# A change to a kernel

A Trainium2 kernel in raw Bass. Each change is traced through the code before it is run; then its result is given, and at the end why.

## The inputs

The reference program's inputs, by name, type and shape:

~~~text
x: float32 [32, 128, 128]
itok_B_0_2: int32 [32]
itok_B_0_7: int32 [32]
fside_BxSxS_0: float32 [32, 128, 128]
itok_B_0_5: int32 [32]
L0_cond_W1: float32 [128, 32]
L0_cond_b1: float32 [32]
L0_cond_v: float32 [32]
L1_cond_weight: float32 [8, 128, 128]
L1_cond_bias: float32 [8, 128]
L2_cond_wi: float32 [5, 128, 512]
L2_cond_wo: float32 [5, 512, 128]
L2_cond_swi: float32 [2, 128, 512]
L2_cond_swo: float32 [2, 512, 128]
L2_cond_g1: float32 [384, 128]
L2_cond_g2: float32 [128, 3]
L3_cond_braak_embed: float32 [6, 128]
~~~

## The kernel

This version passes the check below. Parts that the changes do not touch are left out, as marked.

~~~python
from contextlib import ExitStack
import concourse.bass as bass
from concourse import mybir
F32 = mybir.dt.float32
F32R = mybir.dt.float32r
BF16 = mybir.dt.bfloat16
I32 = mybir.dt.int32
ALU = mybir.AluOpType
ACT = mybir.ActivationFunctionType
AX = mybir.AxisListType.X
GS = 4
NEG = -1e30
class Group:
    def __init__(self, number, slot, turn):
        self.n, self.p, self.turn = number, slot, turn
        self.first = isinstance(number, int) and number == 0
        self.fresh = isinstance(turn, int) and turn == 0
def fixed(n):
    return Group(n, n % 2, n // 2)
def looped(i, off):
    return Group(i * 2 + off, off % 2, i + off // 2)
def build(nc, x, tok_mask, tok_subj, side, tok_stage, w1, b1, v, subj_w, subj_b, wi, wo, swi, swo, g1, g2, embed, out):
    B, S, D = x.shape
    A = w1.shape[1]
    NSUB = subj_w.shape[0]
    NEXP, _, F = wi.shape
    NSTAGE = embed.shape[0]
    NSH = swi.shape[0]
    FC = F // 128
    NG = B // GS
    EX = 1 + NSH
    CH = EX * FC
    NH = 3
    N = GS * S
    assert S == 128 and D == 128 and GS * A == 128 and NG % 2 == 0 and N == 512
    with ExitStack() as ctx:
        def sb(name, shape, dt=F32):
            return ctx.enter_context(nc.sbuf_tensor(name, shape, dt))
        def sem(name):
            return ctx.enter_context(nc.semaphore(name))
# ... lines 41 to 43 left out
        identb = sb("identb", [128, 128], BF16)
        ones = sb("ones", [128, 128])
        masks = sb("masks", [128, NEXP, S], BF16)
        toks = sb("toks", [1, 3, B], I32)
        tokb = sb("tokb", [128, 2, B], I32)
        tokf = sb("tokf", [128, 2, B])
        row_i = sb("row_i", [128, 1], I32)
        row = sb("row", [128, 1])
        is0 = sb("is0", [128, B])
        is1 = sb("is1", [128, B])
        up = sb("up", [128, 1])
        down = sb("down", [128, 1])
        cnt = sb("cnt", [128, B])
# ... lines 57 to 68 stand in the diff
        swi_h = sb("swi_h", [128, NSH, F], F32R)
        swi_l = sb("swi_l", [128, NSH, F], F32R)
        swo_in = sb("swo_in", [128, NSH, FC, D])
        swo_h = sb("swo_h", [128, NSH, FC, D], F32R)
        swo_l = sb("swo_l", [128, NSH, FC, D], F32R)
        g1_sb = sb("g1_sb", [128, EX, D])
        g2_sb = sb("g2_sb", [128, EX])
        x_in = [sb(f"x_in{p}", [128, GS, D]) for p in range(2)]
        mask_in = [sb(f"mask_in{p}", [128, GS, S], BF16) for p in range(2)]
        wsub = [sb(f"wsub{p}", [128, GS, D]) for p in range(2)]
        wi_in = [sb(f"wi_in{p}", [128, GS, F]) for p in range(2)]
        wo_in = [sb(f"wo_in{p}", [128, GS, FC, D]) for p in range(2)]
        side_in = [sb(f"side_in{p}", [128, GS, D]) for p in range(2)]
        emb_in = [sb(f"emb_in{p}", [128, GS, S]) for p in range(2)]
        x2t = [sb(f"x2t{p}", [128, GS, S]) for p in range(2)]
# ... lines 84 to 91 stand in the diff
        rec1 = sb("rec1", [128, GS])
        p1 = sb("p1", [128, GS, S])
        pn = sb("pn", [128, GS, S])
        pnt = sb("pnt", [128, GS, S])
# ... lines 96 to 107 left out
        x3t = sb("x3t", [128, GS, S])
# ... lines 109 to 123 left out
        ld_tok = sems("ld_tok", 3)
        ld_tokb, ld_w1, ld_rows, ld_subj, ld_bias, ld_swi, ld_swo, ld_gate = (
            sem(n) for n in ("ld_tokb", "ld_w1", "ld_rows", "ld_subj", "ld_bias", "ld_swi", "ld_swo",
                             "ld_gate"))
# ... lines 128 to 141 stand in the diff
        h_ps, h_sb, hl_sb, hid_used, eo_sb = (sem(n) for n in ("h_ps", "h_sb", "hl_sb", "hid_used", "eo_sb"))
        g1_ps, gprod_sb, g2_ps, gnmax_sb, gsh_sb, gexp_sb, gsum_sb, grec_sb, gw_sb, x3_sb = (
            sem(n) for n in ("g1_ps", "gprod_sb", "g2_ps", "gnmax_sb", "gsh_sb", "gexp_sb", "gsum_sb", "grec_sb",
                             "gw_sb", "x3_sb"))
        kt_ps, kt_sb, qt_sb, x3n_ps, x3n_sb, at_ps, nmax2_sb, p2_sb, rec2_sb, p2t_ps, p2t_sb, pv_ps, out_rdy = (
            sem(n) for n in ("kt_ps", "kt_sb", "qt_sb", "x3n_ps", "x3n_sb", "at_ps", "nmax2_sb", "p2_sb", "rec2_sb",
                             "p2t_ps", "p2t_sb", "pv_ps", "out_rdy"))
        def flat(t):
            return t[:].rearrange("p b s -> p (b s)")
        def acc_of(g, e):
            return ab[(EX * g.p + e) % 2]
        ALL = slice(0, GS)
        def one(b):
            return slice(b, b + 1)
        def count(samples):
            return samples.stop - samples.start
        def picks(eng, g, row, entries):
            return [eng.value_load(toks[0:1, row, bass.ds(g.n * GS + b, 1)], min_val=0, max_val=entries - 1)
                    for b in range(GS)]
        def front_bank(g):
            return kb if isinstance(g.n, int) and g.n == 1 else fb
        def back_bank(g, b):
            return (fb, hb[0], hb[1], hb[2])[b] if isinstance(g.n, int) and g.n == NG - 1 else kb
        def pipeline(eng, front, step, back, peeled=0):
            front(fixed(0))
            step(None, fixed(0), fixed(1))
            with eng.Fori(0, (NG - 2 - peeled) // 2) as i:
                for u in range(2):
# ... lines 170 to 176 left out
        def _(sp):
            def load_x(g):
                sp.dma_start(x_in[g.p][:], x[bass.ds(g.n * GS, GS)].rearrange("b s d -> s b d")).then_inc(ld_x[g.p], 16)
            def load_mask(g, kinds):
                for b in range(GS):
                    sp.dma_start(mask_in[g.p][:, b, :], masks[:, bass.ds(kinds[b], 1), :]).then_inc(ld_mask[g.p], 16)
            def load_front(g):
                kinds = picks(sp, g, 0, NEXP)
# ... lines 185 to 192 stand in the diff
                    sp.dma_start(wi_in[g.p][:, b, :],
                                 wi[bass.ds(kinds[b], 1)].rearrange("o d f -> d (o f)")).then_inc(ld_wi[g.p], 16)
                for b in range(GS):
                    sp.dma_start(wo_in[g.p][:, b, :, :],
                                 wo[bass.ds(kinds[b], 1)].rearrange("o (c f) d -> f (o c) d", c=FC)).then_inc(ld_wo[g.p], 16)
            def load_side(g):
                if not g.fresh or not isinstance(g.n, int):
                    sp.wait_ge(h_ps, CH * g.n + 1)
                sp.dma_start(side_in[g.p][:],
                             side[bass.ds(g.n * GS, GS)].rearrange("b s d -> s b d")).then_inc(ld_side[g.p], 16)
            def store(g, b, count):
# ... lines 204 to 221 stand in the diff
                load_side(gm)
                if gf is not None and not (isinstance(gf.n, int) and gf.n == NG - 1):
                    load_front(Group(gf.n + 1, 1 - gf.p, gf.turn + gf.p))
                if gb_ is not None:
                    sp.wait_ge(out_rdy, GS * (gb_.n + 1))
# ... lines 227 to 234 left out
        def _(pool):
# ... lines 236 to 239 left out
            pool.wait_ge(pool_set, 4)
            nc.gpsimd.affine_select(out=ident[:], in_=ident[:], compare_op=ALU.not_equal, fill=1.0, base=0,
                                    pattern=[[-1, 128]], channel_multiplier=1).then_inc(ident_set, 1)
            nc.gpsimd.affine_select(out=masks[:, 0, :], in_=masks[:, 0, :], compare_op=ALU.is_ge, fill=NEG, base=0,
                                    pattern=[[-1, S]], channel_multiplier=1).then_inc(masks_set, 1)
            nc.gpsimd.affine_select(out=masks[:, 1, :], in_=masks[:, 1, :], compare_op=ALU.is_ge, fill=NEG, base=0,
                                    pattern=[[1, S]], channel_multiplier=-1).then_inc(masks_set, 1)
# ... lines 247 to 259 stand in the diff
                stages = picks(pool, g, 2, NSTAGE)
                for b in range(GS):
                    pool.dma_start(emb_in[g.p][:, b, :],
                                   embed[bass.ds(stages[b], 1)].to_broadcast([128, S])).then_inc(ld_emb[g.p], 16)
            def split_x2(g):
                pool.wait_ge(x2h_sb, g.n + 1)
                if not g.fresh:
                    pool.wait_ge(h_ps, CH * (g.n - 1))
                nc.gpsimd.tensor_tensor(x2l[g.p][:], flat(x2t[g.p]), x2h[g.p][:].bitcast(F32),
                                        ALU.subtract).then_inc(x2l_sb, 1)
            def query(g, samples=ALL):
                pool.wait_ge(x3_sb, EX * (GS * g.n + samples.stop))
                pool.wait_ge(ld_emb[g.p], 16 * GS * (g.turn + 1))
                nc.gpsimd.tensor_tensor(qt[:, samples, :], x3t[:, samples, :], emb_in[g.p][:, samples, :],
                                        ALU.add).then_inc(qt_sb, count(samples))
            def step(gb_, gm, gf):
                if gf is not None and not gf.fresh:
                    load_wsub(gf)
# ... lines 278 to 310 stand in the diff
                    nc.scalar.activation(p1[:, b, :], front_bank(g)[:, b, :], ACT.Exp, bias=nmax1[:, b:b + 1],
                                         accum_out=sum1[:, b:b + 1]).then_inc(p1_sb, 1)
            def copy_pnt(g):
                act.wait_ge(pnt_ps, g.n + 1)
                nc.scalar.copy(flat(pnt), flat(front_bank(g))).then_inc(pnt_sb, 1)
            def copy_x1(g):
                act.wait_ge(x1_ps, g.n + 1)
                nc.scalar.copy(flat(x1t), flat(front_bank(g))).then_inc(x1_sb, 1)
            def split_x2(g):
                act.wait_ge(x2_sb, g.n + 1)
                if not g.fresh:
                    act.wait_ge(h_ps, CH * (g.n - 1))
                nc.scalar.activation(x2h[g.p][:], flat(x2t[g.p]), ACT.Identity).then_inc(x2h_sb, 1)
# ... lines 324 to 343 left out
            def exp2(g, samples=ALL):
                act.wait_ge(nmax2_sb, GS * g.n + samples.stop)
# ... lines 346 to 348 left out
            def copy_p2t(g, samples=ALL):
                act.wait_ge(p2t_ps, GS * g.n + samples.stop)
                nc.scalar.copy(p2t[:, samples, :], back_bank(g, samples.start)[:, samples, :]
# ... lines 352 to 373 stand in the diff
                    if c % FC == 2 and c > FC:
                        expert_out(gm, c // FC - 1)
                    if gb_ is not None:
# ... lines 377 to 381 left out
                        if c == 7:
                            exp2(gb_)
# ... lines 384 to 397 stand in the diff
                        if c == 7:
                            copy_x1(gf)
                        if c == 9:
                            split_x2(gf)
                expert_out(gm, EX - 1)
            def back(g):
                copy_kt(g)
                gate(g)
# ... lines 406 to 413 stand in the diff
                copy_p2t(g, one(3))
# ... lines 415 to 450 stand in the diff
                nc.vector.tensor_scalar(cnt[:], is0[:], up[:, 0:1], float(S - 1), ALU.mult, ALU.add).then_inc(cnt_set, 1)
                dve.wait_ge(cnt_set, 5)
                nc.vector.scalar_tensor_tensor(out=cnt[:], in0=is1[:], scalar=down[:, 0:1], in1=cnt[:],
                                               op0=ALU.mult, op1=ALU.add).then_inc(cnt_set, 1)
            def subjects():
                for n in range(2):
                    dve.wait_ge(subj_ps, n + 1)
                    half = slice(n * NSUB // 2, (n + 1) * NSUB // 2)
                    nc.vector.tensor_tensor(subj_t[:, half, :], hb[n][:],
                                            ident[:].rearrange("p (o s) -> p o s", o=1).to_broadcast([128, GS, S]),
# ... lines 461 to 466 stand in the diff
            def norm1(g):
                dve.wait_ge(p1_sb, GS * (g.n + 1))
                nc.vector.tensor_tensor(den1[:], sum1[:], cnt[:, bass.ds(g.n * GS, GS)], ALU.mult).then_inc(den1_sb, 1)
                dve.wait_ge(den1_sb, g.n + 1)
                nc.vector.reciprocal(rec1[:], den1[:]).then_inc(rec1_sb, 1)
                dve.wait_ge(rec1_sb, g.n + 1)
# ... lines 473 to 475 left out
            def add_bias(g):
                dve.wait_ge(x2_ps, g.n + 1)
                if not g.fresh:
                    dve.wait_ge(x3_sb, EX * GS * (g.n - 1))
                nc.vector.tensor_tensor(x2t[g.p][:], front_bank(g)[:],
                                        bias[:, bass.ds(g.n * GS, GS)].rearrange("p (b o) -> p b o", o=1)
                                        .to_broadcast([128, GS, S]), ALU.add).then_inc(x2_sb, 1)
# ... lines 483 to 487 left out
            def gate1(g):
                dve.wait_ge(g1_ps, g.n + 1)
                nc.vector.scalar_tensor_tensor(
                    out=gprod[:], in0=gb[:, 0, 0:GS].rearrange("p (b o) -> p b o", o=1).to_broadcast([128, GS, EX]),
                    scalar=0.0, in1=g2_sb[:].rearrange("p (o e) -> p o e", o=1).to_broadcast([128, GS, EX]),
                    op0=ALU.max, op1=ALU.mult).then_inc(gprod_sb, 1)
            def gate2(g):
                dve.wait_ge(g2_ps, g.n + 1)
                logits = gb[:, 1, 0:GS * EX].rearrange("p (b e) -> p b e", e=EX)
                nc.vector.tensor_reduce(gnmax[:], logits, AX, ALU.max, negate=True).then_inc(gnmax_sb, 1)
                dve.wait_ge(gnmax_sb, g.n + 1)
                nc.vector.tensor_tensor(gsh[:], logits, gnmax[:].rearrange("p (b o) -> p b o", o=1)
                                        .to_broadcast([128, GS, EX]), ALU.add).then_inc(gsh_sb, 1)
            def gate3(g, mixed=True):
                dve.wait_ge(gexp_sb, g.n + 1)
                nc.vector.tensor_reduce(gsum[:], gexp[:], AX, ALU.add).then_inc(gsum_sb, 1)
                dve.wait_ge(gsum_sb, g.n + 1)
                nc.vector.reciprocal(grec[:], gsum[:]).then_inc(grec_sb, 1)
                dve.wait_ge(grec_sb, g.n + 1)
                nc.vector.tensor_tensor(gw[:], gexp[:], grec[:].rearrange("p (b o) -> p b o", o=1)
                                        .to_broadcast([128, GS, EX]), ALU.mult).then_inc(gw_sb, 1)
                dve.wait_ge(gw_sb, g.n + 1)
                if not mixed:
                    return
                for e in range(EX):
                    for b in range(GS):
                        mix(g, b, e, EX * GS * g.n + GS * (e - 1) + b + 1)
            def mix(g, b, e, before):
                if e:
                    dve.wait_ge(x3_sb, before)
                nc.vector.scalar_tensor_tensor(out=x3t[:, b, :], in0=eo[:, e, b, :], scalar=gw[:, b, e:e + 1],
                                               in1=(x3t if e else x2t[g.p])[:, b, :], op0=ALU.mult,
                                               op1=ALU.add).then_inc(x3_sb, 1)
# ... lines 521 to 524 left out
            def norm2(g, samples=ALL):
                dve.wait_ge(p2_sb, GS * g.n + samples.stop)
                nc.vector.reciprocal(rec2[:, samples], sum2[:, samples]).then_inc(rec2_sb, count(samples))
            def result(g, samples=ALL):
                dve.wait_ge(pv_ps, GS * g.n + samples.stop)
                dve.wait_ge(x3n_sb, g.n + 1)
                dve.wait_ge(rec2_sb, GS * g.n + samples.stop)
                for b in range(samples.start, samples.stop):
                    nc.vector.scalar_tensor_tensor(out=out_sb[:, bass.ds(g.n * GS + b, 1), :],
                                                   in0=back_bank(g, b)[:, b, :], scalar=rec2[:, b:b + 1],
# ... lines 535 to 552 stand in the diff
                        hidden_low(gm, c)
                    if gb_ is not None:
                        if c == 1:
# ... lines 556 to 565 stand in the diff
                    if gb_ is not None:
                        if c == 2:
                            gate3(gb_)
                        if c == 6:
# ... lines 570 to 597 stand in the diff
            pipeline(dve, front, step, back)
        @block.tensor
        def _(pe):
            def columns():
                pe.wait_ge(rows_set, 1)
                pe.wait_ge(pool_set, 4)
# ... lines 604 to 606 left out
            def subjects():
                pe.wait_ge(ld_subj, 16)
                for n in range(NSUB):
                    t = nc.tensor.transpose(hb[n // GS][:, n % GS, :], subj_in[:, n, :], ident[:])
                    if n % GS == GS - 1:
                        t.then_inc(subj_ps, 1)
                pe.wait_ge(onehot_set, 1)
                pe.wait_ge(ld_bias, 16)
                pe.wait_ge(cols_set, 1)
                nc.tensor.matmul(gb[:, 0, 0:B], bias_rows[:], onehot[:], start=True, stop=True).then_inc(bias_ps, 1)
            def x_turn(g):
                pe.wait_ge(ld_x[g.p], 16 * (g.turn + 1))
                if not g.fresh:
                    pe.wait_ge(x2_sb, g.n)
                for b in range(GS):
# ... lines 622 to 638 stand in the diff
                    t = nc.tensor.transpose(front_bank(g)[:, b, :], pn[:, b, :], ident[:])
                t.then_inc(pnt_ps, 1)
            def pooled(g):
                pe.wait_ge(pnt_sb, g.n + 1)
                for b in range(GS):
                    m = nc.tensor.matmul(front_bank(g)[:, b, :], x_in[g.p][:, b, :], pnt[:, b, :], start=True, stop=True)
                m.then_inc(x1_ps, 1)
# ... lines 646 to 651 left out
            def hid(g, c):
                e, k = c // FC, c % FC
                cols = slice(k * 128, (k + 1) * 128)
# ... lines 655 to 707 left out
            def key_turn(g):
                pe.wait_ge(ld_side[g.p], 16 * (g.turn + 1))
                for b in range(GS):
                    t = nc.tensor.transpose(kb[:, b, :], side_in[g.p][:, b, :], ident[:])
                t.then_inc(kt_ps, 1)
            def x3_turn(g, samples=ALL):
                pe.wait_ge(x3_sb, EX * (GS * g.n + samples.stop))
                pe.wait_ge(kt_sb, g.n + 1)
                for b in range(samples.start, samples.stop):
                    t = nc.tensor.transpose(kb[:, b, :], x3t[:, b, :], ident[:])
                t.then_inc(x3n_ps, count(samples))
            def scores2(g, samples=ALL):
                pe.wait_ge(qt_sb, GS * g.n + samples.stop)
                if back_bank(g, 0) is kb:
                    pe.wait_ge(x3n_sb, g.n + 1)
                for b in range(samples.start, samples.stop):
                    m = nc.tensor.matmul(back_bank(g, b)[:, b, :], qt[:, b, :], kt[:, b, :], start=True, stop=True)
                m.then_inc(at_ps, count(samples))
            def p2_turn(g, samples=ALL):
                pe.wait_ge(p2_sb, GS * g.n + samples.stop)
                for b in range(samples.start, samples.stop):
                    t = nc.tensor.transpose(back_bank(g, b)[:, b, :], p2[:, b, :], ident[:])
                t.then_inc(p2t_ps, count(samples))
            def attend(g, samples=ALL):
                pe.wait_ge(p2t_sb, GS * g.n + samples.stop)
                for b in range(samples.start, samples.stop):
                    m = nc.tensor.matmul(back_bank(g, b)[:, b, :], p2t[:, b, :], side_in[g.p][:, b, :],
                                         start=True, stop=True)
                m.then_inc(pv_ps, count(samples))
            def front(g):
                h = fixed(1)
# ... lines 739 to 759 stand in the diff
                for c in range(CH + 2):
                    if c == CH and gb_ is not None:
                        attend(gb_)
# ... lines 763 to 766 left out
                    if gb_ is not None:
# ... lines 768 to 774 left out
                        if c == 6:
                            scores2(gb_)
                        if c == 8:
# ... lines 778 to 790 stand in the diff
                        if c == 7:
                            pooled(gf)
                        if c == 8:
                            subject(gf)
            def back(g):
                pe.wait_ge(out_rdy, GS * g.n)
# ... lines 797 to 809 stand in the diff
        "L2_cond_g2", "L3_cond_braak_embed"]
def kernel(**inputs):
# ... lines 812 to 823 left out
~~~

## The check

Each version is built for the chip and then run in the instruction-level simulator with its race detector on. The run must end, and the outputs must be finite and agree with the reference within bounds. A version can fail by a data race, a semaphore race, a deadlock, NaN or inf, wrong values, a read of memory that it has not written, or a refusal by the build. The simulator fills memory that was never written with NaN and refuses most reads of bytes that still belong to an earlier tile.

## Change 1, to the kernel above

~~~diff
--- before.py
+++ after.py
@@ -57,12 +57,18 @@
         onehot = sb("onehot", [NSUB, B])
         bias_rows = sb("bias_rows", [NSUB, D])
         bias = sb("bias", [128, B])
-        w1p = sb("w1p", [128, GS, 128])
         w1_in = sb("w1_in", [128, A])
         rows_in = sb("rows_in", [1, 2, A])
         rows_rep = sb("rows_rep", [1, 2, GS, A])
         cols = sb("cols", [128, 2])
-        vp = sb("vp", [128, GS, 128])
+        w1_h = sb("w1_h", [128, GS, A], F32R)
+        w1_l = sb("w1_l", [128, GS, A], F32R)
+        is_lo = sb("is_lo", [128, 1])
+        v_h = sb("v_h", [128, 1], F32R)
+        v_neg = sb("v_neg", [128, 1])
+        vs = sb("vs", [128, 128], F32R)
+        kind0 = sb("kind0", [128, S], BF16)
+        kind1 = sb("kind1", [128, S], BF16)
         subj_in = sb("subj_in", [128, NSUB, D])
         subj_t = sb("subj_t", [128, NSUB, D])
         swi_in = sb("swi_in", [128, NSH, F])
@@ -84,8 +90,10 @@
         x2h = [sb(f"x2h{p}", [128, N], F32R) for p in range(2)]
         x2l = [sb(f"x2l{p}", [128, N], F32R) for p in range(2)]
         out_sb = sb("out_sb", [128, B, D])
-        xt = sb("xt", [128, GS, S])
-        th = sb("th", [128, S])
+        xt_h = sb("xt_h", [128, N], F32R)
+        xt_l = sb("xt_l", [128, N], F32R)
+        th = sb("th", [128, N])
+        ths = sb("ths", [128, N], F32R)
         nmax1 = sb("nmax1", [128, GS])
         sum1 = sb("sum1", [128, GS])
         den1 = sb("den1", [128, GS])
@@ -128,14 +136,14 @@
         ld_x, ld_mask, ld_wsub, ld_wi, ld_wo, ld_side, ld_emb = (
             sems(n) for n in ("ld_x", "ld_mask", "ld_wsub", "ld_wi", "ld_wo", "ld_side", "ld_emb"))
         st_out = sem("st_out")
-        pool_set, masks_set, ident_set, tok_set, cnt_set, pads_zero, w1p_set, rows_set, cols_ps, cols_set, vp_set = (
-            sem(n) for n in ("pool_set", "masks_set", "ident_set", "tok_set", "cnt_set", "pads_zero", "w1p_set",
-                             "rows_set", "cols_ps", "cols_set", "vp_set"))
-        onehot_set = sem("onehot_set")
+        pool_set, masks_set, ident_set, tok_set, cnt_set, rep_zero, w1_set, rows_set, cols_ps, cols_set, vs_set = (
+            sem(n) for n in ("pool_set", "masks_set", "ident_set", "tok_set", "cnt_set", "rep_zero", "w1_set",
+                             "rows_set", "cols_ps", "cols_set", "vs_set"))
+        onehot_set, kinds_set, mask0_set, lo_set = (sem(n) for n in ("onehot_set", "kinds_set", "mask0_set", "lo_set"))
         bias_ps, bias_set, subj_ps, subj_set, sw_hi, sw_lo = (
             sem(n) for n in ("bias_ps", "bias_set", "subj_ps", "subj_set", "sw_hi", "sw_lo"))
-        xt_ps, xt_sb, z_ps, th_sb, sc_ps, nmax1_sb, p1_sb, den1_sb, rec1_sb, pn_sb = (
-            sem(n) for n in ("xt_ps", "xt_sb", "z_ps", "th_sb", "sc_ps", "nmax1_sb", "p1_sb", "den1_sb", "rec1_sb",
+        xt_ps, xth_sb, xtl_sb, z_ps, th_sb, ths_sb, sc_ps, nmax1_sb, p1_sb, den1_sb, rec1_sb, pn_sb = (
+            sem(n) for n in ("xt_ps", "xth_sb", "xtl_sb", "z_ps", "th_sb", "ths_sb", "sc_ps", "nmax1_sb", "p1_sb", "den1_sb", "rec1_sb",
                              "pn_sb"))
         pnt_ps, pnt_sb, x1_ps, x1_sb, x2_ps, x2_sb, x2h_sb, x2l_sb = (
             sem(n) for n in ("pnt_ps", "pnt_sb", "x1_ps", "x1_sb", "x2_ps", "x2_sb", "x2h_sb", "x2l_sb"))
@@ -185,8 +193,8 @@
                 sp.wait_ge(x2_ps, g.n - 1)
                 load_x(g)
                 load_mask(g, kinds)
-            def load_mid(g, kinds=None):
-                kinds = kinds or picks(sp, g, 0, NEXP)
+            def load_mid(g):
+                kinds = picks(sp, g, 0, NEXP)
                 if not g.fresh:
                     sp.wait_ge(hid_used, CH * (g.n - 2) + FC)
                 for b in range(GS):
@@ -204,18 +212,27 @@
                 sp.dma_start(out[bass.ds(g.n * GS + b, count)].rearrange("b s d -> s b d"),
                              out_sb[:, bass.ds(g.n * GS + b, count), :]).then_inc(st_out, 16)
             def front(g):
-                for n, t in enumerate((tok_mask, tok_subj, tok_stage)):
+                def token_row(n):
+                    t = (tok_mask, tok_subj, tok_stage)[n]
                     sp.dma_start(toks[:, n, :], t.rearrange("(a b) -> a b", a=1)).then_inc(ld_tok[n], 16)
-                    if n == 0:
-                        load_x(g)
+                token_row(0)
+                load_x(g)
+                for n, t in enumerate((tok_mask, tok_subj)):
+                    sp.dma_start(tokb[:, n, :], t.rearrange("(a b) -> a b", a=1).to_broadcast([128, B])).then_inc(ld_tokb, 16)
+                sp.dma_start(w1_in[:], w1).then_inc(ld_w1, 16)
+                for n, t in enumerate((b1, v)):
+                    sp.dma_start(rows_in[:, n, :], t.rearrange("(o a) -> o a", o=1)).then_inc(ld_rows, 16)
                 sp.dma_start(subj_in[:], subj_w.rearrange("s o h -> o s h")).then_inc(ld_subj, 16)
+                token_row(1)
+                load_x(fixed(1))
+                sp.dma_start(bias_rows[:], subj_b).then_inc(ld_bias, 16)
+                token_row(2)
                 sp.wait_ge(ld_tok[0], 16)
-                kinds = picks(sp, g, 0, NEXP)
-                sp.wait_ge(masks_set, 3)
-                load_mask(g, kinds)
-                load_x(fixed(1))
-                load_mid(g, kinds)
-                load_mask(fixed(1), picks(sp, fixed(1), 0, NEXP))
+                load_mid(g)
+                sp.dma_start(swi_in[:], swi.rearrange("e d f -> d e f")).then_inc(ld_swi, 16)
+                sp.dma_start(swo_in[:], swo.rearrange("e (c f) d -> f e c d", c=FC)).then_inc(ld_swo, 16)
+                sp.dma_start(g1_sb[:], g1.rearrange("(c k) d -> k c d", c=EX)).then_inc(ld_gate, 16)
+                sp.dma_start(g2_sb[:], g2).then_inc(ld_gate, 16)
             def step(gb_, gm, gf):
                 if gf is not None:
                     load_mid(gf)
@@ -247,13 +264,10 @@
             nc.gpsimd.affine_select(out=masks[:, 2:NEXP, :], in_=masks[:, 2:NEXP, :], compare_op=ALU.not_equal,
                                     fill=NEG, base=0, pattern=[[0, NEXP - 2], [-1, S]],
                                     channel_multiplier=1).then_inc(masks_set, 1)
-            pool.dma_start(bias_rows[:], subj_b).then_inc(ld_bias, 16)
-            pool.dma_start(swi_in[:], swi.rearrange("e d f -> d e f")).then_inc(ld_swi, 16)
-            pool.dma_start(swo_in[:], swo.rearrange("e (c f) d -> f e c d", c=FC)).then_inc(ld_swo, 16)
-            pool.dma_start(g1_sb[:], g1.rearrange("(c k) d -> k c d", c=EX)).then_inc(ld_gate, 16)
-            pool.dma_start(g2_sb[:], g2).then_inc(ld_gate, 16)
             def load_wsub(g):
                 subjs = picks(pool, g, 1, NSUB)
+                if g.first:
+                    pool.wait_ge(subj_set, 2)
                 for b in range(GS):
                     pool.dma_start(wsub[g.p][:, b, :], subj_t[:, bass.ds(subjs[b], 1), :]).then_inc(ld_wsub[g.p], 16)
             def load_emb(g):
@@ -278,33 +292,27 @@
                 if gb_ is not None:
                     query(gb_)
                 load_emb(gm)
-                if gf is not None and not gf.fresh:
+                if gf is not None:
                     split_x2(gf)
             def front(g):
                 pool.wait_ge(ld_tok[1], 16)
-                pool.wait_ge(ld_tok[2], 16)
-                pool.wait_ge(subj_set, 2)
                 load_wsub(g)
                 load_wsub(fixed(1))
                 split_x2(g)
-                split_x2(fixed(1))
+                pool.wait_ge(ld_tok[2], 16)
             def back(g):
                 for b in range(GS):
                     query(g, one(b))
             pipeline(pool, front, step, back)
         @block.scalar
         def _(act):
-            act.dma_start(w1_in[:], w1).then_inc(ld_w1, 16)
-            for n, t in enumerate((b1, v)):
-                act.dma_start(rows_in[:, n, :], t.rearrange("(o a) -> o a", o=1)).then_inc(ld_rows, 16)
-            for n, t in enumerate((tok_mask, tok_subj)):
-                act.dma_start(tokb[:, n, :], t.rearrange("(a b) -> a b", a=1).to_broadcast([128, B])).then_inc(ld_tokb, 16)
-            def copy_xt(g):
+            def high_xt(g):
                 act.wait_ge(xt_ps, g.n + 1)
-                nc.scalar.copy(flat(xt), flat(front_bank(g))).then_inc(xt_sb, 1)
+                nc.scalar.activation(xt_h[:], flat(front_bank(g)), ACT.Identity).then_inc(xth_sb, 1)
             def tanh(g):
                 act.wait_ge(z_ps, g.n + 1)
-                nc.scalar.activation(th[:], front_bank(g)[:, 0, :], ACT.Tanh, bias=cols[:, 0:1]).then_inc(th_sb, 1)
+                for t in (th, ths):
+                    nc.scalar.activation(t[:], flat(front_bank(g)), ACT.Tanh, bias=cols[:, 0:1]).then_inc(th_sb, 1)
             def exp1(g):
                 act.wait_ge(nmax1_sb, g.n + 1)
                 for b in range(GS):
@@ -352,22 +360,17 @@
                                ).then_inc(p2t_sb, count(samples))
             def front(g):
                 h = fixed(1)
-                copy_xt(g)
+                high_xt(g)
                 act.wait_ge(cols_set, 1)
                 tanh(g)
-                copy_xt(h)
+                high_xt(h)
                 exp1(g)
                 tanh(h)
                 copy_pnt(g)
+                copy_x1(g)
                 exp1(h)
-                copy_x1(g)
+                split_x2(g)
                 copy_pnt(h)
-                split_x2(g)
-                act.wait_ge(ld_swi, 16)
-                nc.scalar.activation(swi_h[:], swi_in[:], ACT.Identity).then_inc(sw_hi, 1)
-                copy_x1(h)
-                act.wait_ge(ld_swo, 16)
-                nc.scalar.activation(swo_h[:], swo_in[:], ACT.Identity).then_inc(sw_hi, 1)
             def step(gb_, gm, gf):
                 for c in range(CH):
                     hidden(gm, c)
@@ -384,14 +387,21 @@
                         if c == 9:
                             copy_p2t(gb_)
                     if gf is not None and gf.fresh:
+                        if c == 0:
+                            act.wait_ge(ld_swi, 16)
+                            nc.scalar.activation(swi_h[:], swi_in[:], ACT.Identity).then_inc(sw_hi, 1)
                         if c == 1:
+                            copy_x1(gf)
+                            act.wait_ge(ld_swo, 16)
+                            nc.scalar.activation(swo_h[:], swo_in[:], ACT.Identity).then_inc(sw_hi, 1)
+                        if c == 3:
                             split_x2(gf)
                     elif gf is not None:
                         if c == 0:
-                            copy_xt(gf)
-                        if c == 1:
+                            high_xt(gf)
+                        if c == 2:
                             tanh(gf)
-                        if c == 3:
+                        if c == 4:
                             exp1(gf)
                         if c == 6:
                             copy_pnt(gf)
@@ -406,8 +416,8 @@
                 exp2(g, one(0))
                 exp2(g, one(1))
                 copy_p2t(g, one(0))
+                copy_p2t(g, one(1))
                 exp2(g, one(2))
-                copy_p2t(g, one(1))
                 exp2(g, one(3))
                 copy_x3n(g)
                 copy_p2t(g, one(2))
@@ -415,36 +425,62 @@
             pipeline(act, front, step, back)
         @block.vector
         def _(dve):
-            def setup():
-                nc.vector.memset(rows_rep[:], 0.0).then_inc(pads_zero, 1)
-                nc.vector.memset(w1p[:], 0.0).then_inc(pads_zero, 1)
-                nc.vector.memset(vp[:], 0.0).then_inc(pads_zero, 1)
+            def setup1():
+                nc.vector.memset(rows_rep[:], 0.0).then_inc(rep_zero, 1)
+                for q in range(4):
+                    nc.vector.memset(is_lo[q * 32:(q + 1) * 32, :], float(q % 2)).then_inc(lo_set, 1)
+                dve.wait_ge(ld_w1, 16)
+                w1_wide = w1_in[:].rearrange("p (o a) -> p o a", o=1).to_broadcast([128, GS, A])
+                nc.vector.tensor_copy(w1_h[:], w1_wide).then_inc(w1_set, 1)
+                dve.wait_ge(w1_set, 1)
+                nc.vector.tensor_tensor(w1_l[:], w1_wide, w1_h[:].bitcast(F32), ALU.subtract).then_inc(w1_set, 1)
                 dve.wait_ge(ld_rows, 32)
-                dve.wait_ge(pads_zero, 3)
+                dve.wait_ge(rep_zero, 1)
                 nc.vector.tensor_tensor(rows_rep[:], rows_rep[:],
                                         rows_in[:].rearrange("o n (u a) -> o n u a", u=1)
                                         .to_broadcast([1, 2, GS, A]), ALU.add).then_inc(rows_set, 1)
-                dve.wait_ge(ld_w1, 16)
-                for b in range(GS):
-                    nc.vector.tensor_copy(w1p[:, b, b * A:(b + 1) * A], w1_in[:]).then_inc(w1p_set, 1)
+            def setup2():
                 dve.wait_ge(cols_ps, 2)
+                dve.wait_ge(lo_set, 4)
                 nc.vector.tensor_copy(cols[:], gb[:, 2, 0:2]).then_inc(cols_set, 1)
                 dve.wait_ge(cols_set, 1)
-                for b in range(GS):
-                    rows = slice(b * A, (b + 1) * A)
-                    nc.vector.tensor_scalar(vp[rows, b, :], vp[rows, b, :], cols[rows, 1:2], None,
-                                            ALU.add).then_inc(vp_set, 1)
+                nc.vector.tensor_copy(v_h[:], cols[:, 1:2]).then_inc(vs_set, 1)
+                dve.wait_ge(vs_set, 1)
+                nc.vector.tensor_scalar(v_neg[0:64, :], v_h[0:64, :].bitcast(F32), -1.0, None,
+                                        ALU.mult).then_inc(vs_set, 1)
+                nc.vector.tensor_tensor(v_neg[64:128, :], v_h[64:128, :].bitcast(F32), cols[64:128, 1:2],
+                                        ALU.subtract).then_inc(vs_set, 1)
+                dve.wait_ge(vs_set, 3)
+                nc.vector.tensor_scalar(vs[:], ones[:], v_neg[:, 0:1], None, ALU.mult).then_inc(vs_set, 1)
                 dve.wait_ge(ident_set, 1)
                 nc.vector.tensor_copy(identb[:], ident[:]).then_inc(ident_set, 1)
+            def kinds():
                 dve.wait_ge(pool_set, 4)
                 nc.vector.tensor_copy(row[:], row_i[:]).then_inc(tok_set, 1)
                 dve.wait_ge(ld_tokb, 32)
                 nc.vector.tensor_copy(tokf[:], tokb[:]).then_inc(tok_set, 1)
+                dve.wait_ge(masks_set, 3)
+                nc.vector.tensor_tensor(kind0[:], masks[:, 0, :], masks[:, 2, :], ALU.subtract).then_inc(kinds_set, 1)
+                nc.vector.tensor_tensor(kind1[:], masks[:, 1, :], masks[:, 2, :], ALU.subtract).then_inc(kinds_set, 1)
                 dve.wait_ge(tok_set, 2)
+                nc.vector.tensor_scalar(is0[:], tokf[:, 0, :], 0.0, None, ALU.is_equal).then_inc(cnt_set, 1)
+                nc.vector.tensor_scalar(is1[:], tokf[:, 0, :], 1.0, None, ALU.is_equal).then_inc(cnt_set, 1)
                 nc.vector.tensor_scalar(onehot[:], tokf[0:NSUB, 1, :], row[0:NSUB, 0:1], None,
                                         ALU.is_equal).then_inc(onehot_set, 1)
-                nc.vector.tensor_scalar(is0[:], tokf[:, 0, :], 0.0, None, ALU.is_equal).then_inc(cnt_set, 1)
-                nc.vector.tensor_scalar(is1[:], tokf[:, 0, :], 1.0, None, ALU.is_equal).then_inc(cnt_set, 1)
+            def make_masks(g):
+                dve.wait_ge(cnt_set, 2)
+                dve.wait_ge(kinds_set, 2)
+                for b in range(GS):
+                    nc.vector.scalar_tensor_tensor(out=mask_in[g.p][:, b, :], in0=kind0[:],
+                                                   scalar=is0[:, g.n * GS + b:g.n * GS + b + 1], in1=masks[:, 2, :],
+                                                   op0=ALU.mult, op1=ALU.add).then_inc(mask0_set, 1)
+                for b in range(GS):
+                    dve.wait_ge(mask0_set, 2 * GS * g.n + b + 1)
+                    nc.vector.scalar_tensor_tensor(out=mask_in[g.p][:, b, :], in0=kind1[:],
+                                                   scalar=is1[:, g.n * GS + b:g.n * GS + b + 1],
+                                                   in1=mask_in[g.p][:, b, :],
+                                                   op0=ALU.mult, op1=ALU.add).then_inc(mask0_set, 1)
+            def counts():
                 nc.vector.tensor_scalar(up[:], row[:], 1.0, float(2 - S), ALU.mult, ALU.add).then_inc(cnt_set, 1)
                 nc.vector.tensor_scalar(down[:], row[:], -1.0, 1.0, ALU.mult, ALU.add).then_inc(cnt_set, 1)
                 dve.wait_ge(cnt_set, 4)
@@ -461,6 +497,14 @@
                                             ALU.add).then_inc(subj_set, 1)
                 dve.wait_ge(bias_ps, 1)
                 nc.vector.tensor_copy(bias[:], gb[:, 0, 0:B]).then_inc(bias_set, 1)
+            def low_xt(g):
+                dve.wait_ge(xth_sb, g.n + 1)
+                nc.vector.tensor_tensor(xt_l[:], flat(front_bank(g)), xt_h[:].bitcast(F32),
+                                        ALU.subtract).then_inc(xtl_sb, 1)
+            def stack_tanh(g):
+                dve.wait_ge(th_sb, 2 * (g.n + 1))
+                nc.vector.scalar_tensor_tensor(out=ths[:], in0=ths[:].bitcast(F32), scalar=is_lo[:, 0:1], in1=th[:],
+                                               op0=ALU.mult, op1=ALU.subtract).then_inc(ths_sb, 1)
             def max1(g):
                 dve.wait_ge(sc_ps, g.n + 1)
                 nc.vector.tensor_reduce(nmax1[:], front_bank(g)[:], AX, ALU.max, negate=True).then_inc(nmax1_sb, 1)
@@ -535,18 +579,22 @@
                                                    in1=x3n[:, b, :], op0=ALU.mult, op1=ALU.add).then_inc(out_rdy, 1)
             def front(g):
                 h = fixed(1)
-                setup()
+                setup1()
+                kinds()
+                setup2()
+                low_xt(g)
+                make_masks(g)
+                stack_tanh(g)
+                subjects()
+                counts()
+                low_xt(h)
                 max1(g)
+                make_masks(h)
                 norm1(g)
-                subjects()
+                stack_tanh(h)
                 max1(h)
+                add_bias(g)
                 norm1(h)
-                add_bias(g)
-                dve.wait_ge(sw_hi, 1)
-                nc.vector.tensor_tensor(swi_l[:], swi_in[:], swi_h[:].bitcast(F32), ALU.subtract).then_inc(sw_lo, 1)
-                add_bias(h)
-                dve.wait_ge(sw_hi, 2)
-                nc.vector.tensor_tensor(swo_l[:], swo_in[:], swo_h[:].bitcast(F32), ALU.subtract).then_inc(sw_lo, 1)
             def step(gb_, gm, gf):
                 for c in range(CH):
                     if c >= FC:
@@ -556,10 +604,22 @@
                             gate1(gb_)
                         if c == 2:
                             gate2(gb_)
-                    if gf is not None and not gf.fresh:
+                    if gf is not None and gf.fresh:
+                        if c == 0:
+                            dve.wait_ge(sw_hi, 1)
+                            nc.vector.tensor_tensor(swi_l[:], swi_in[:], swi_h[:].bitcast(F32),
+                                                    ALU.subtract).then_inc(sw_lo, 1)
                         if c == 2:
-                            max1(gf)
-                        if c == 4:
+                            add_bias(gf)
+                            dve.wait_ge(sw_hi, 2)
+                            nc.vector.tensor_tensor(swo_l[:], swo_in[:], swo_h[:].bitcast(F32),
+                                                    ALU.subtract).then_inc(sw_lo, 1)
+                    elif gf is not None:
+                        if c == 0:
+                            low_xt(gf)
+                        if c == 2:
+                            stack_tanh(gf)
+                        if c == 5:
                             norm1(gf)
                         if c == 8:
                             add_bias(gf)
@@ -570,28 +630,31 @@
                             max2(gb_)
                         if c == 8:
                             norm2(gb_)
+                    if gf is not None and not gf.fresh and c == 3:
+                        max1(gf)
                 if gb_ is not None:
                     result(gb_)
             def back(g):
-                def shares(b):
-                    for e in range(EX):
-                        mix(g, b, e, EX * (GS * g.n + b) + e)
+                def shares(b, experts):
+                    for e in experts:
+                        for i in (b, b + 1):
+                            mix(g, i, e, EX * (GS * g.n + b) + 2 * (e - 1) + i - b + 1)
                 gate1(g)
                 gate2(g)
                 gate3(g, mixed=False)
-                shares(0)
-                shares(1)
+                shares(0, range(EX))
+                shares(2, range(1))
                 max2(g, one(0))
-                shares(2)
+                shares(2, range(1, 2))
                 max2(g, one(1))
-                shares(3)
+                shares(2, range(2, EX))
                 norm2(g, one(0))
+                norm2(g, one(1))
                 max2(g, one(2))
-                norm2(g, one(1))
                 max2(g, one(3))
                 result(g, one(0))
+                result(g, one(1))
                 norm2(g, one(2))
-                result(g, one(1))
                 norm2(g, one(3))
                 result(g, one(2))
                 result(g, one(3))
@@ -622,17 +685,19 @@
                     t = nc.tensor.transpose(front_bank(g)[:, b, :], x_in[g.p][:, b, :], ident[:])
                 t.then_inc(xt_ps, 1)
             def z(g):
-                pe.wait_ge(xt_sb, g.n + 1)
-                for b in range(GS):
-                    m = nc.tensor.matmul(front_bank(g)[:, 0, :], w1p[:, b, :], xt[:, b, :], start=b == 0, stop=b == GS - 1)
-                m.then_inc(z_ps, 1)
+                pe.wait_ge(xtl_sb, g.n + 1)
+                zb, wh, wl = flat(front_bank(g)), w1_h[:].rearrange("p b a -> p (b a)"), w1_l[:].rearrange("p b a -> p (b a)")
+                nc.tensor.matmul(zb, wh, xt_h[:], start=True, stop=False)
+                nc.tensor.matmul(zb, wl, xt_h[:], start=False, stop=False)
+                nc.tensor.matmul(zb, wh, xt_l[:], start=False, stop=True).then_inc(z_ps, 1)
             def scores1(g):
-                pe.wait_ge(th_sb, g.n + 1)
-                pe.wait_ge(ld_mask[g.p], 16 * GS * (g.turn + 1))
-                for b in range(GS):
-                    nc.tensor.matmul(front_bank(g)[:, b, :], identb[:], mask_in[g.p][:, b, :], start=True, stop=False)
-                    m = nc.tensor.matmul(front_bank(g)[:, b, :], vp[:, b, :], th[:], start=False, stop=True)
-                m.then_inc(sc_ps, 1)
+                pe.wait_ge(ths_sb, g.n + 1)
+                if g.fresh:
+                    pe.wait_ge(mask0_set, 2 * GS * (g.n + 1))
+                else:
+                    pe.wait_ge(ld_mask[g.p], 16 * GS * g.turn)
+                nc.tensor.matmul(flat(front_bank(g)), identb[:], flat(mask_in[g.p]), start=True, stop=False)
+                nc.tensor.matmul(flat(front_bank(g)), vs[:], ths[:], start=False, stop=True).then_inc(sc_ps, 1)
             def pn_turn(g):
                 pe.wait_ge(pn_sb, GS * (g.n + 1))
                 for b in range(GS):
@@ -739,21 +804,20 @@
                 pe.wait_ge(ident_set, 1)
                 x_turn(g)
                 columns()
-                pe.wait_ge(w1p_set, GS)
+                pe.wait_ge(w1_set, 2)
                 z(g)
+                subjects()
                 x_turn(h)
-                pe.wait_ge(vp_set, GS)
+                pe.wait_ge(vs_set, 4)
                 pe.wait_ge(ident_set, 2)
                 scores1(g)
-                subjects()
                 z(h)
                 pn_turn(g)
+                pooled(g)
                 scores1(h)
-                pooled(g)
-                pn_turn(h)
                 pe.wait_ge(bias_set, 1)
                 subject(g)
-                pooled(h)
+                pn_turn(h)
                 pe.wait_ge(subj_set, 2)
                 pe.wait_ge(ld_gate, 32)
             def step(gb_, gm, gf):
@@ -778,13 +842,15 @@
                             p2_turn(gb_)
                     if gf is not None and gf.fresh:
                         if c == 0:
+                            pooled(gf)
+                        if c == 1:
                             subject(gf)
                     elif gf is not None:
                         if c == 0:
                             x_turn(gf)
-                        if c == 1:
+                        if c == 2:
                             z(gf)
-                        if c == 2:
+                        if c == 3:
                             scores1(gf)
                         if c == 6:
                             pn_turn(gf)
@@ -797,13 +863,20 @@
                 key_turn(g)
                 gate1(g)
                 gate2(g)
-                for b in range(GS + 2):
-                    if b < GS:
-                        x3_turn(g, one(b))
-                        scores2(g, one(b))
-                    if b >= 2:
-                        p2_turn(g, one(b - 2))
-                        attend(g, one(b - 2))
+                for b in (0, 2):
+                    for i in (b, b + 1):
+                        x3_turn(g, one(i))
+                        scores2(g, one(i))
+                    if b == 0:
+                        p2_turn(g, one(0))
+                        p2_turn(g, one(1))
+                    else:
+                        for i in (0, 1):
+                            attend(g, one(i))
+                for i in (2, 3):
+                    p2_turn(g, one(i))
+                for i in (2, 3):
+                    attend(g, one(i))
             pipeline(pe, front, step, back)
 _INS = ["x", "itok_B_0_2", "itok_B_0_7", "fside_BxSxS_0", "itok_B_0_5", "L0_cond_W1", "L0_cond_b1", "L0_cond_v",
         "L1_cond_weight", "L1_cond_bias", "L2_cond_wi", "L2_cond_wo", "L2_cond_swi", "L2_cond_swo", "L2_cond_g1",
~~~

### Trace

1. The hunks, in order.
 - 57: `w1p`, `vp` give way to `w1_h/l`, `is_lo`, `v_h`, `v_neg`, `vs`, `kind0/1`.
 - 84: `xt` becomes `xt_h/l`; `th` widens to N; `ths` is new.
 - 128: new semaphores.
 - 185, 204: SP loses the `kinds` argument, the first mask loads and the `masks_set` wait; it gains the weight loads.
 - 247, 278: Pool loses five setup DMAs; `load_wsub` takes the `subj_set` wait.
 - 278–406 (ACT): `high_xt`, a double `tanh`, rounding moved into `step`.
 - 415–570 (DVE): `setup1/2`, `kinds`, `make_masks`, `low_xt`, `stack_tanh`; `back` mixes samples in pairs.
 - 622–797 (PE): float32r `z`, `scores1`; reordered front and `back`.

2. Does the stacked score give the same number? `w1_h` repeats 32 columns four times, so `zb` is [128, 512], one full bank of 2 KiB. `is_lo` is 0, 1, 0, 1 by quadrant, so `ths*is_lo - th` gives -th, then rounded(th) - th, then repeats. `v_neg` is -v_h on 0:64 and v_h - v on 64:128. The four products are v_h·th, v_h·low, v_l·th, v_l·low. The signs cancel and the sum is v·tanh. All columns of `vs` are equal, as a score broadcast over rows needs. The low row takes its difference from the value that ACT rounded.

3. Are the new names written before they are read? `is_lo` has four increments, and `dve.wait_ge(lo_set, 4)` precedes `stack_tanh`. `vs_set` counts 1 (`v_h`), 3 (both halves of `v_neg`), 4 (`vs`), and PE waits for 4. `w1_set` reaches 2 and PE waits for 2. The two inputs on 64:128 share a start quadrant.

4. `xt_h`, `xt_l`, `th`, `ths` have one copy. `high_xt(1)` follows `tanh(0)` on ACT, which waited `z_ps >= 1`, so `z(0)` has read `xt_h`. `low_xt(1)` waits `xth_sb >= 2`, behind the same event. `tanh(1)` follows `exp1(0)`, which waited `nmax1_sb`, hence `sc_ps`, hence `scores1(0)`. The same chain holds for n = 2 and later. In the bank, `xtl_sb` lies between the readers and `z`, and `ths_sb` between `tanh` and `scores1`.

5. Masks for groups 0 and 1. `kind0*is0 + masks2` with is0 = 1 gives 1e30 - 1e30 = 0 on the diagonal, and -1e30 elsewhere where mask 0 has it. `mask0_set` reaches 8 after group 0 and 16 after group 1; the second pass waits `8n + b + 1`, and `scores1` waits 8 and 16. For g = 2, turn 1, PE waits `16 * GS * 1` = 64, which is four DMAs. The SP wait on `masks_set` is gone, but `load_mask(2)` follows `sp.wait_ge(x2_ps, 1)`, reached through `scores1(0)` and DVE's own `masks_set, 3` wait. `mask_in[0]` has been read by then.

6. Does the first step deadlock? PE runs `pooled(1)` at c = 0 and `subject(1)` at c = 1; ACT runs `copy_x1(1)` at c = 1 after `hidden(0, 1)`, and PE issues `hid(0, 1)` earlier. DVE's `add_bias(1)` at c = 2 follows, then ACT's `split_x2(1)` at c = 3. The wait on `sw_lo` in `hid` is left out. In later steps `scores1` at c = 3 needs `stack_tanh`, behind DVE's `gate2`; the PE trip that issues `gate2` is left out too. Nothing printed shows a cycle.

7. Buffers in the front: `p1` is rewritten by `exp1(1)` after `copy_pnt(0)`, thus after `norm1(0)`. `pnt` is rewritten after `copy_x1(0)`, thus after `pooled(0)`. `x1t` is rewritten after `split_x2(0)`, thus after `subject(0)`. `cnt` is read in `norm1(0)` behind `p1_sb`, which comes from `max1(0)`, issued after `counts()`.

8. DVE `back`: do the waits inside `shares` match? `x3_sb` stands at `EX*GS*g.n`; call that 0. With `swi`, `g1` and so on given, NSH is at least 1. For EX = 3, `shares(0, range(EX))` issues e0s0 (1), e0s1 (2), e1s0 (3), e1s1 (4), e2s0 (5), e2s1 (6). The guard `EX*b + 2*(e-1) + i - b + 1` gives 1 and 2 for e = 1, then 3 and 4 for e = 2. Each is the sample's preceding mix. For b = 2 the base is 6: e1 waits 7 and 8, e2 waits 9 and 10. The mixer's own chain is sound.

9. Do the readers of `x3t` still wait for the right count? They are untouched: `pe.wait_ge(x3_sb, EX * (GS * g.n + samples.stop))` in `x3_turn` and the same wait with `pool.` in `query`. For `one(0)` the value is 3. The old order finished sample 0 at 3 (e0, e1, e2 of one sample). In the new order count 3 is e1s0, and the last write to `x3t[:, 0, :]`, e2s0, is count 5.

10. Is there another line that holds PE or Pool until 5? `x3_turn` also waits `kt_sb`, which comes from the key copy, not from the mix. `gate2` on PE precedes the mix. `query` also waits `ld_emb`, a DMA. On DVE, e2s0 waits only `x3_sb >= 3`, the very count that releases the readers. So PE's transpose of `x3t[:, 0, :]`, Pool's add from it and DVE's write to it are released together, with nothing between them. The engines run independently and synchronize only by semaphores, as the Trainium skill's architecture overview states.

11. Sample 1 waits 6 and finishes at 6, which is right. Sample 2 waits 9 (e1s2) and finishes at 11, so the fault repeats. Sample 3 waits 12 and is right. With EX = 2, sample 0 waits 2 and finishes at 3, so the fault does not depend on EX = 3. The steady `step` uses ALL, where the wait equals the full count, so only the last group is hit.

12. PE `back` order: `p2_turn(0)`, `p2_turn(1)` come before the x3 turns of samples 2 and 3; DVE's `max2(0)` and `max2(1)` are interleaved with finite waits, and ACT's `copy_p2t(0)`, `copy_p2t(1)` follow `exp2(1)`. No cycle shows.

13. Weighing: the front and the steady loop close on printed lines, apart from the left-out waits. The tail's pair order breaks the meaning of `EX * (GS * g.n + samples.stop)`. The forecast is an unordered read of `x3t` samples 0 and 2 against the last mix, on every schedule. Wrong values could follow from it, but the race detector should report the race first.

Verdict before the run: it fails with a data race (chance of passing: 4 in 100).

### Result

The version failed with a data race.

~~~text
RaceCondition: Single-core race (core 0)
READ(x3t) without proper synchronization with prior op WRITE(x3t) which is DVE instruction #369, but this READ is only synchronized with DVE instructions through #367.
Prior Instruction I-2467 : DVE TensorScalarPtr wait:S[x3_sb]>=87 out=[dt.float32@x3t_set:[[512, 128], [1, 128]]] in=[dt.float32@eo_set+1024:[[1536, 128], [1, 128]], dt.float32@gw_set+2:[[12, 128], [1, 1]], dt.float32@x3t_set:[[512, 128], [1, 128]]] op0=AluOpType.mult reverse0=False op1=AluOpType.add reverse1=False apply_transpose=False is_tensor_scalar_addr=False is_scalar_tensor_tensor=True is_tensor_tensor_scan=False negate_second_output=False  update:S[x3_sb]++1
Current Instruction I-3388 :  PE Matmult wait:S[kt_sb]>=8 out=[dt.float32@kb_set:[[512, 128], [1, 128]]] in=[dt.float32@ident_set:[[128, 128], [1, 128]], dt.float32@x3t_set:[[512, 128], [1, 128]]] start_tensor_calc=True stop_tensor_calc=True is_transpose=True tile_size=(128, 128) tile_position=(0, 0)  update:S[x3n_ps]++1
  Fi
~~~

## Trying a fix

Steps 9 and 10 found it: DVE #369, waiting `x3_sb` >= 87, is e2s0 for group 7; the PE transpose with `kt_sb` >= 8 is ordered only through #367, count 87. Both readers, `x3_turn` and `query`, need the sample's final count in pair order: 89, and 95 for sample 2.

~~~diff
--- before.py
+++ after.py
@@ -157,4 +157,7 @@
         def flat(t):
             return t[:].rearrange("p b s -> p (b s)")
+        def x3_done(g, samples):
+            odd = samples.stop % 2
+            return EX * GS * g.n + EX * (samples.stop + odd) - odd
         def acc_of(g, e):
             return ab[(EX * g.p + e) % 2]
@@ -283,5 +286,5 @@
                                         ALU.subtract).then_inc(x2l_sb, 1)
             def query(g, samples=ALL):
-                pool.wait_ge(x3_sb, EX * (GS * g.n + samples.stop))
+                pool.wait_ge(x3_sb, x3_done(g, samples))
                 pool.wait_ge(ld_emb[g.p], 16 * GS * (g.turn + 1))
                 nc.gpsimd.tensor_tensor(qt[:, samples, :], x3t[:, samples, :], emb_in[g.p][:, samples, :],
@@ -777,5 +780,5 @@
                 t.then_inc(kt_ps, 1)
             def x3_turn(g, samples=ALL):
-                pe.wait_ge(x3_sb, EX * (GS * g.n + samples.stop))
+                pe.wait_ge(x3_sb, x3_done(g, samples))
                 pe.wait_ge(kt_sb, g.n + 1)
                 for b in range(samples.start, samples.stop):
~~~

With `EX` 3 the waits become 5, 6, 11 and 12 above 84, exactly each sample's last mix; `ALL` still gives 12 per group. No deadlock appears: the first pair is mixed before `max2` of sample 0, and counts 11 and 12 need only the scores of samples 0 and 1. The remaining risk is a second fault behind this one, through left-out lines or the float32r path's values. Chance of passing: 87 in 100.

The patched version passed the check.

The run confirms that waits of 89, 90, 95 and 96 close the race, and that no second fault was hidden behind it in the simulator; the patched version was not run on a chip. The patch cures the fault: `x3_done` gives each sample's last count and no more, so neither the pair order nor a legal overlap is given up. Both readers changed in one run, so `query`'s hunk is not proven alone. The printed code shows no other place to mend.

## Why change 1 failed

Where one engine's writes each increment the semaphore in turn, as the mixes do here, a wait for a count covers a write only if its value reaches that write's own increment. The rule comes from the code and the message. Before the change each sample's mixes in `back` ended before the next sample's began, so `EX * (GS * g.n + samples.stop)` was the sample's last count.

A chip could be harmed too: the Trainium skill's architecture overview says engines run in parallel and synchronize only through semaphores.

The trace in hindsight. The forecast before the first run was right, and steps 8 to 11 decided it and hold. Step 11's EX = 2 remark stands, though the run has EX = 3. Step 6 leaned on left-out lines for `hid`, `sw_lo` and the PE trip that issues `gate2`. The patched version's pass supports steps 2 to 7 and 12 in the simulator only.

To carry over. When a change reorders the instructions that increment one counting semaphore, recompute at every consumer that waits on it the count at which the last write to the bytes it reads falls, including in functions the diff leaves untouched.
